# A change to a kernel

A Trainium2 kernel in raw Bass. Each change is traced through the code before it is run; then its result is given, and at the end why.

## The inputs

The reference program's inputs, by name, type and shape:

~~~text
x: float32 [8, 512, 256]
ctx_1024: float32 [8, 512, 256]
mask_Bx1xS2_bf1: bool [8, 1, 512]
L0_xattn_Wk: float32 [256, 256]
L0_xattn_bk: float32 [256]
L0_xattn_Wv: float32 [256, 256]
L0_xattn_bv: float32 [256]
L0_xattn_Wq: float32 [256, 256]
L0_xattn_bq: float32 [256]
L0_xattn_Wo: float32 [256, 256]
L0_xattn_bo: float32 [256]
L0_ffn_ln1_g: float32 [256]
L0_ffn_ln1_b: float32 [256]
L0_ffn_ln2_g: float32 [256]
L0_ffn_ln2_b: float32 [256]
L0_ffn_w_qkv: float32 [256, 768]
L0_ffn_w_o: float32 [256, 256]
L0_ffn_w_gate: float32 [256, 8]
L0_ffn_w1: float32 [8, 256, 1024]
L0_ffn_b1: float32 [8, 1024]
L0_ffn_w2: float32 [8, 1024, 256]
L0_ffn_b2: float32 [8, 256]
L1_xattn_Wq: float32 [256, 256]
L1_xattn_bq: float32 [256]
L1_xattn_Wk: float32 [256, 256]
L1_xattn_bk: float32 [256]
L1_xattn_Wv: float32 [256, 256]
L1_xattn_bv: float32 [256]
L1_ffn_w_gate: int32 [768, 256]
L1_ffn_w_up: int32 [768, 256]
L1_ffn_w_down: int32 [256, 768]
~~~

## The kernel

This version passes the check below. Parts that the changes do not touch are left out, as marked.

~~~python
import math
import numpy as np
import concourse.bass as bass
from concourse import mybir
from contextlib import ExitStack
F32 = mybir.dt.float32
BF16 = mybir.dt.bfloat16
I32 = mybir.dt.int32
U8 = mybir.dt.uint8
U32 = mybir.dt.uint32
F16 = mybir.dt.float16
ALU = mybir.AluOpType
ACT = mybir.ActivationFunctionType
AX = mybir.AxisListType
ds = bass.ds
P = 128
B, S, D = 8, 512, 256
TT = S // P
DC = D // P
# ... lines 20 to 26 left out
E_N, FF = 8, 1024
FC = FF // P
NT = B * TT
TE = 256
CHOSEN = 2
XSCALE = 16.0
TILES = CHOSEN * B * S // TE + E_N - 1
REGION = B * S // TE + 1
XROWS = (E_N * REGION + 1) * TE
EW = 2 * 2 * 2048
WSCALE = 64.0
# ... lines 38 to 42 left out
        self.eng, self.sem, self.n = eng, sem, 0
# ... lines 44 to 50 left out
class Ctx:
    def __init__(self, nc, tag, stack):
        self.nc, self.tag, self.stack, self.sems = nc, tag, stack, []
    def sb(self, name, shape, dt=F32):
        return self.stack.enter_context(self.nc.sbuf_tensor(f"{self.tag}_{name}", shape, dt))
    def ps(self, name, shape, dt=F32):
        return self.stack.enter_context(self.nc.psum_tensor(f"{self.tag}_{name}", shape, dt))
    def sem(self, name):
        self.sems.append(self.stack.enter_context(self.nc.semaphore(f"{self.tag}_{name}")))
        return self.sems[-1]
# ... lines 61 to 67 left out
class Arena:
    def __init__(self, tile, at=0):
        self.tile, self.at = tile, at
    def take(self, shape, dt=F32):
        n = math.prod(shape[1:]) * (1 if dt == F16 else 2)
        ap = self.tile[0:shape[0], self.at:self.at + n]
        self.at += n
        if dt != F16:
            ap = ap.bitcast(dt)
        names = "abcdefg"[:len(shape) - 1]
        if len(names) == 1:
            return ap
        return ap.rearrange(f"p ({' '.join(names)}) -> p {' '.join(names)}",
                            **{n_: k for n_, k in zip(names, shape[1:])})
# ... lines 82 to 124 left out
class Heads:
# ... lines 126 to 128 left out
        self.ident, self.identh = arena.take([P, P]), arena.take([P, P], F16)
        self.idm, self.cmq, self.cmk = (arena.take([P, 3, P], F16) for _ in range(3))
        self.in_ = [stack.enter_context(nc.semaphore(f"heads_in{s}")) for s in range(SLOTS)]
    def load(self, sp, hb, e, qk, mask):
        s, b, blk, at = hb % SLOTS, hb // 2, hb % 2, e * RT
        src = qk[b].rearrange("k r (u d e h) s -> k r u e d (h s)", u=DC, e=2, h=GH)
        for kq, tile, first, mid, second in ((KK, self.k[s], LOW, HD, HIGH), (QQ, self.q[s], HIGH, 2 * HD, LOW)):
            for part, lo, hi in ((first, 0, mid), (second, mid, KROWS)):
                run = src[kq, part, blk, e]
                if hi - lo > HD:
                    run = run.unsqueeze(0).to_broadcast([2, HD, GH * S])
                sp.dma_start(tile[at + lo:at + hi].rearrange("p h n -> p (h n)"), run).then_inc(self.in_[s], 16)
        if mask is not None:
            sp.dma_start(self.k[s][at + KROWS:at + KROWS + 1, :, :],
                         mask[b:b + 1, :].unsqueeze(1).to_broadcast([1, GH, S])).then_inc(self.in_[s], 16)
LOADS0, LOADS1 = 10, 8
FIRST_LOADS = 3
def phase_first(nc, c, w, scr, vall, heads, pk, w16):
# ... lines 147 to 155 left out
    ident = heads.ident
    m8, row = c.sb("m8", [B, S], U8), c.sb("row", [B, S], F16)
    psT = c.ps("psT", [P, DC * S])
    psK, psQ, psV = ([c.ps(f"{n}{k}", [P, S]) for k in range(2)] for n in ("psK", "psQ", "psV"))
# ... lines 160 to 163 left out
     v_free) = (
        c.sem(n) for n in ("set_done", "m_ready", "wh_ready", "wl_ready", "bias_ready", "ch_ready", "ctx_ready",
                           "x_read", "var_ready", "va_ready", "rstd_ready", "nmr_ready", "y_ready", "t_ps",
                           "yh_ready", "yT_ready", "k_ps", "kh_ready", "kl_ready", "q_ps", "qh_ready", "ql_ready",
                           "v_ps", "v_free"))
    QS, KS = WS16 * YS4, WS16
    CONSTS = 7 + SLOTS
    with nc.Block() as block:
        @block.sync
        def _(sp):
            def load(n):
                if n >= 2:
                    sp.wait_ge(y_ready, n - 1)
                sp.dma_start(xin[n % 2][:], scr["x_src"][n].rearrange("(t p) d -> p t d", p=P)
                             ).then_inc(x_in[n % 2], 16)
                if n >= 2:
                    sp.wait_ge(ctx_ready, n - 1)
                sp.dma_start(cin[n % 2][:], scr["c_src"][n].rearrange("(c p) s -> p c s", p=P)
                             ).then_inc(c_in[n % 2], 16)
# ... lines 183 to 358 left out
def phase_second(nc, c, w, scr, vall, oall, xall, norm, heads, pk, w16):
# ... lines 360 to 363 left out
    wo, bo = c.sb("wo", [P, DC, D]), c.sb("bo", [P, D])
    lng, lnb, lnx = c.sb("lng", [P, DC]), c.sb("lnb", [P, DC]), c.sb("lnx", [P, DC, P])
# ... lines 366 to 369 left out
    ident = heads.ident
    psT = c.ps("psT", [P, DC * S])
    psK, psQ, psV = ([c.ps(f"{n}{k}", [P, S]) for k in range(2)] for n in ("psK", "psQ", "psV"))
# ... lines 373 to 376 left out
     q_ps, qh_ready, ql_ready, v_ps, v_free) = (
        c.sem(n) for n in ("set_done", "q_set", "g_ready", "wh_ready", "wl_ready", "bias_ps", "bias_ready",
                           "xb_ready", "o_ready", "xo_ready", "x_read", "var_ready", "va_ready", "rstd_ready",
                           "nmr_ready", "y_ready", "t_ps", "u_ps", "yh_ready", "yT_ready", "k_ps", "kh_ready",
                           "kl_ready", "q_ps", "qh_ready", "ql_ready", "v_ps", "v_free"))
# ... lines 382 to 386 left out
    def psV_count(kind, n, v):
        return 2 * projections.index((kind, n)) + v + 1
    with nc.Block() as block:
        @block.sync
        def _(sp):
            def load(n):
                if n >= 2:
                    sp.wait_ge(xo_ready, 2 * (n - 1))
                sp.dma_start(xin[n % 2][:], scr["x_src"][n].rearrange("(t p) d -> p t d", p=P)
                             ).then_inc(x_in[n % 2], 16)
# ... lines 397 to 564 left out
        def _(pe):
            def psV_free(kind, n, v):
                before = 2 * projections.index((kind, n)) + v - 1
                if before <= 0:
                    return
                done = projections[:(before - 1) // 2 + 1]
                outs = sum(2 for k, _ in done if k == "o")
                own = 1 if before % 2 else 2
                last_kind = done[-1][0]
                if last_kind == "o":
                    pe.wait_ge(xo_ready, outs - 2 + own)
                else:
                    pe.wait_ge(v_free, 2 * len(done) - outs - 2 + own)
# ... lines 578 to 607 left out
            for n in range(B):
                pe.wait_ge(y_ready, n + 1)
                pe.wait_ge(o_ready, min(n + 3, B))
                if n > 0:
                    pe.wait_ge(yT_ready, n)
                transposes(pe, psT, y[n % 2], ident[:]).then_inc(t_ps, 1)
# ... lines 614 to 620 left out
                pe.wait_ge(yT_ready, n + 1)
                project(KK, psK, k_ps, kl_ready)
                for v in range(2):
                    psV_free("v", n, v)
                    tall(pe, psV[v][:, 0:D], yT, w16, VV, 2 * v)
                    tall(pe, psV[v][:, D:2 * D], yT, w16, VV, 2 * v + 1).then_inc(v_ps, 1)
# ... lines 627 to 629 left out
def phase_attention(nc, c, causal, scr, vall, oall, heads, extra, spare, prep):
# ... lines 631 to 633 left out
    K6, Q6, ident, identh, idm, cmq, cmk = (heads.k, heads.q, heads.ident, heads.identh, heads.idm, heads.cmq,
# ... lines 635 to 649 left out
    nrow_in = [c.sem(f"nrow_in{s}") for s in range(2)]
    (s_ps, s_free, e_ps, p_ready, pv_done, nparts_ready, nT_ps, nrow_ready, oT_ready, o_ps, rc_ready,
     on_ready) = (
        c.sem(n) for n in ("s_ps", "s_free", "e_ps", "p_ready", "pv_done", "nparts_ready", "nT_ps",
                           "nrow_ready", "oT_ready", "o_ps", "rc_ready", "on_ready"))
    if causal:
        masked = c.sem("masked")
    else:
        mask_set, pair_ready, prep_own = c.sem("mask_set"), c.sem("pair_ready"), c.sem("prep_own")
        raw_in, pair_out = ([c.sem(f"{n}{p}") for p in range(2)] for n in ("raw_in", "pair_out"))
# ... lines 660 to 684 left out
        return units.index(next(u for u in units if u[0] == t and c4 in u[1]))
# ... lines 686 to 701 left out
    with nc.Block() as block:
        @block.gpsimd
        def _(pool):
            if causal:
                for G in range(G_ALL):
                    for t in range(TT):
                        own = [k for k, u in enumerate(units) if u[0] == t]
# ... lines 709 to 712 left out
                        pool.wait_ge(p_ready, G * NU + own[-1] + 1)
# ... lines 714 to 747 left out
        def _(sp):
# ... lines 749 to 770 left out
            for G in range(G_ALL):
# ... lines 772 to 784 left out
                elif 4 <= G < 12:
                    k, half, part = (G - 4) // 4, (G - 4) // 2 % 2, slice((G - 4) % 2 * 1024, (G - 4) % 2 * 1024 + 1024)
                    sp.dma_start(scr["ew_to"][:, 5, k, half, part], scr["ew"][5, k, :, half, part]
                                 ).then_inc(scr["ew_in"], 16)
# ... lines 789 to 792 left out
        def _(pe):
            def banks_free(use):
                if place[use] < 2:
                    return
                kind, g, p = uses[place[use] - 2]
# ... lines 798 to 894 left out
        def _(act):
            def evacuate(G):
# ... lines 897 to 899 left out
                act.copy(oT[G % 2][:], psO[:]).then_inc(oT_ready, 1)
            def shift_rows(G):
# ... lines 902 to 904 left out
                act.copy(nrow[G % 2][:], psSh[0:4, banks(misc(G - 1)) + 1, 0:S]).then_inc(nrow_ready, 1)
# ... lines 906 to 930 left out
        def _(dve):
            def top(G, p):
# ... lines 933 to 936 left out
                dve.wait_ge(s_ps, G * U + order.index(t) * GH + (GH if i is None else 2 * i + 2))
# ... lines 938 to 944 left out
            def normalise(G):
# ... lines 946 to 950 left out
                dve.tensor_tensor(oall[:, G // NG, :, g * GH * HD:(g + 1) * GH * HD]
# ... lines 952 to 954 left out
                                  .to_broadcast([P, TT, GH, HD]), ALU.mult).then_inc(on_ready, 1)
# ... lines 956 to 965 left out
def scatter_rows(pool, xs, slots, n, t, rows, out):
    for k in range(CHOSEN):
        at = n * TT + t
        pool.indirect_dma_start(xs, bass.IndirectOffsetOnAxis(slots[:, k, at:at + 1], 0), rows[:, t, :], None
                                ).then_inc(out, 16)
def phase_gates(nc, c, w, scr, oall, xall, norm1, ew_to, ew_in, slots, gsel, hist, ones, xs_out, y):
    xres, oT = ([c.sb(f"{n}{p}", [P, TT, D]) for p in range(2)] for n in ("xres", "oT"))
    yT = c.sb("yT", [P, DC, S])
# ... lines 974 to 987 stand in the diff
    slot_f = c.sb("slot_f", [P, CHOSEN, TT])
    psT, psG = c.ps("psT", [P, DC * S]), c.ps("psG", [P, S])
    psL = c.ps("psL", [P, 512])
    psV = [c.ps(f"psV{k}", [P, 2 * D]) for k in range(2)]
# ... lines 992 to 1014 stand in the diff
            for tile, src in consts:
                sp.dma_start(tile[:], src).then_inc(const_in, 16)
            for e in (0, 1, 2, 3, 4):
                for k in range(2):
                    sp.dma_start(ew_to[:, e, k], scr["ew"][e, k]).then_inc(ew_in, 16)
            for e, turned in ((6, B // 2), (7, B)):
                sp.wait_ge(u_ps, turned)
                for k in range(2):
                    sp.dma_start(ew_to[:, e, k], scr["ew"][e, k]).then_inc(ew_in, 16)
        @block.gpsimd
        def _(pool):
            pool.memset(ident[:], 0.0).then_inc(set_done, 1)
            pool.memset(lower[:], 0.0).then_inc(set_done, 1)
            pool.memset(tri[:], 1.0).then_inc(set_done, 1)
            pool.memset(first[:], 0.0).then_inc(set_done, 1)
            pool.wait_ge(set_done, 4)
            pool.affine_select(out=ident[:], in_=ident[:], compare_op=ALU.not_equal, fill=1.0, base=0,
# ... lines 1032 to 1039 left out
            for k in range(CHOSEN):
# ... lines 1041 to 1044 left out
            pool.wait_ge(set_done, N_SET + 1)
            def inverse(n):
                pool.wait_ge(var_ready, n + 1)
# ... lines 1048 to 1054 stand in the diff
                    pool.wait_ge(z_ready, n + 1)
                    pool.wait_ge(slot_ready, n + 1)
                for t in tiles:
                    scatter_rows(pool, scr["xs"], slots, n, t, y[n % 4], xs_out[n % 4])
# ... lines 1059 to 1069 stand in the diff
            link = Chain(dve, own)
            dve.wait_ge(set_done, N_SET + 1)
# ... lines 1072 to 1082 stand in the diff
                dve.wait_ge(stats_done, n + 1)
                for t in range(TT):
                    last = dve.bn_aggr(mv[n % 2][:, t, :], stats[:, t, :])
                last.then_inc(agg_done, 1)
                dve.wait_ge(agg_done, n + 1)
                dve.tensor_scalar(var[:, n], mv[n % 2][:, :, 1], EPS, None, ALU.add).then_inc(var_ready, 1)
# ... lines 1089 to 1092 left out
            def ranks(n):
                dve.wait_ge(l_ps, n + 1)
                dve.tensor_copy(lg[:].rearrange("p t e -> p (t e)"), psL[:, 0:TT * E_N]).then_inc(l_free, 1)
                dve.wait_ge(l_free, n + 1)
                link(dve.tensor_reduce(lmax[:], lg[:], axis=AX.X, op=ALU.max))
                dve.tensor_tensor(ex[:], lg[:], lmax[:, :].unsqueeze(2).to_broadcast([P, TT, E_N]), ALU.subtract
                                  ).then_inc(logit_ready, 1)
# ... lines 1100 to 1108 left out
                if n >= 1:
                    dve.wait_ge(pos_ps, n)
                link(dve.tensor_scalar(sel[:], gate[n % 2][:, :, 1, :], CHOSEN - 0.5, None, ALU.is_lt))
                link(dve.tensor_reduce(part[:], sel[:].rearrange("p t e -> p e t"), axis=AX.X, op=ALU.add))
                dve.tensor_tensor(hist[:, (n + 1) % 2], hist[:, n % 2], part[:], ALU.add).then_inc(hist_ready, 1)
            def weights(n):
                dve.wait_ge(exp_ready, n + 1)
                for t in range(TT):
                    last = dve.scalar_tensor_tensor(out=ex[:, t, :], in0=gate[n % 2][:, t, 1, :],
                                                    scalar=CHOSEN - 0.5, in1=ex[:, t, :], op0=ALU.is_lt,
                                                    op1=ALU.mult)
# ... lines 1120 to 1129 stand in the diff
                         .to_broadcast([P, CHOSEN, TT, E_N]))
                link(dve.tensor_tensor(hot[:], own_rank, which[:], ALU.is_equal))
                dve.wait_ge(pos_ps, n + 1)
                link(dve.tensor_tensor(picked[:], place, hot[:], ALU.mult))
                link(dve.tensor_reduce(slot_f[:], picked[:], axis=AX.X, op=ALU.add))
# ... lines 1135 to 1150 stand in the diff
                if has(k):
# ... lines 1152 to 1159 stand in the diff
                    chosen_gates(k)
        @block.scalar
        def _(act):
# ... lines 1163 to 1169 stand in the diff
                    act.wait_ge(base_ready, n - 1)
                    act.wait_ge(z_ready, n - 1)
                for t in range(TT):
                    last = act.activation(xres[n % 2][:, t, :], xall[:, n, t, :], ACT.Identity,
                                          bias=norm1[:, n, 1, 0, t:t + 1], scale=norm1[:, n, 0, 0, t:t + 1])
                last.then_inc(y1_ready, 1)
            def second_norm(n):
                act.wait_ge(nmr_ready, n + 1)
                if n >= 4:
                    act.wait_ge(xs_out[n % 4], 16 * CHOSEN * TT * (n // 4))
                for t in range(TT):
                    last = act.activation(y[n % 4][:, t, :], xres[n % 2][:, t, :], ACT.Identity,
                                          bias=norm[:, n, 1, t:t + 1], scale=norm[:, n, 0, t:t + 1])
# ... lines 1183 to 1193 stand in the diff
                if has(k + 1):
                    n = k + 1
                    act.wait_ge(tr_ps, n + 1)
                    if n >= 1:
                        act.wait_ge(l_ps, n)
                    for d in range(DC):
                        last = act.activation(yT[:, d, :], psT[:, d * S:(d + 1) * S], ACT.Identity,
                                              bias=lnb[:, d:d + 1], scale=lng[:, d:d + 1])
                    last.then_inc(yT_ready, 1)
                if has(k):
                    act.wait_ge(logit_ready, k + 1)
                    act.activation(ex[:], ex[:], ACT.Exp).then_inc(exp_ready, 1)
                if has(k + 2):
                    second_norm(k + 2)
        @block.tensor
# ... lines 1209 to 1221 stand in the diff
                    pe.matmul(out, ones[:], hist[:, n % 2], start=False, stop=False)
                    for before in range(t):
                        pe.matmul(out, ones[:], sel[:, before], start=False, stop=False)
                    last = pe.matmul(out, tri[:], sel[:, t], start=False, stop=True)
                last.then_inc(pos_ps, 1)
            for k in STEPS:
                n = k + 2
# ... lines 1229 to 1235 stand in the diff
                                last = pe.matmul(psV[v][:, (t % 2) * D:(t % 2 + 1) * D],
# ... lines 1237 to 1249 stand in the diff
                        pe.wait_ge(o_ready, n)
                    transposes(pe, psU, oall[:, n], ident[:]).then_inc(u_ps, 1)
                n = k + 1
                if has(n):
                    pe.wait_ge(z_ready, n + 1)
# ... lines 1255 to 1269 stand in the diff
                    if n >= 1:
                        pe.wait_ge(l_free, n)
                    for t in range(TT):
                        for d in range(DC):
                            last = pe.matmul(psL[:, t * E_N:(t + 1) * E_N], yT[:, d, t * P:(t + 1) * P], wg[:, d, :],
                                             start=d == 0, stop=d == DC - 1)
                    last.then_inc(l_ps, 1)
                if has(k):
                    positions(k)
def phase_experts(nc, c, scr, ew_to, ew_in, slots, hist, ones, xs_out, ys_tile, last_rows):
    moving = Arena(ys_tile)
    xt = [moving.take([P, 2, D]) for p in range(2)]
    xf = [moving.take([P, DC, TE]) for p in range(2)]
    hf = moving.take([P, FC, TE])
# ... lines 1284 to 1289 stand in the diff
    tile_i, tile_f = c.sb("tile_i", [P, TILES], I32), c.sb("tile_f", [P, TILES])
    regions = c.sb("regions", [P, E_N])
# ... lines 1292 to 1303 stand in the diff
    zero = hl[0][:].rearrange("p r f t -> p (r f t)")[:, 0:4 * D].bitcast(F32)
    psX = [c.ps(f"psX{p}", [P, DC * TE]) for p in range(2)]
    psH = [c.ps(f"psH{k}", [P, 2, TE]) for k in range(4)]
    psY = [c.ps(f"psY{k}", [P, 512]) for k in range(2)]
    FP = FC // 2
    (const_in, const_ready, set_done, cnt_ps, tail_ready, map_ready, zero_out, own,
     x_ps, xf_ready, xh_ready, x_ready, h_ps, h_free, hl_ready, y_ps, y_free) = (
# ... lines 1311 to 1317 stand in the diff
            body(s, s)
        with eng.Fori(1, TILES // 2) as i:
            for q in range(2):
                body(i * 2 + q, q)
        if TILES % 2:
            body(TILES - 1, 0)
    def zero_rows(eng, at):
        eng.dma_start(scr["xs"][ds(at, TE)].rearrange("(p h) d -> p (h d)", h=2), zero).then_inc(zero_out, 16)
    with nc.Block() as block:
        @block.sync
        def _(sp):
            sp.dma_start(lng[:], scr["g"]).then_inc(const_in, 16)
            sp.dma_start(lnb[:], scr["b"]).then_inc(const_in, 16)
# ... lines 1331 to 1335 left out
            for p in range(4):
                sp.wait_ge(xs_out[p], 16 * CHOSEN * TT * (B // 4))
            sp.wait_ge(zero_out, 16 * (E_N + 1))
            sp.wait_ge(map_ready, 2)
            def load(s, q):
                e = sp.value_load(emap[0:1, ds(s, 1)], min_val=0, max_val=E_N - 1)
                at = sp.value_load(in_row[0:1, ds(s, 1)], min_val=0, max_val=E_N * REGION * TE)
                if not (isinstance(s, int) and s < 2):
                    sp.wait_ge(x_ps, s - 1)
                    sp.wait_ge(h_free, (s - 1) * FC + 8)
# ... lines 1346 to 1359 stand in the diff
            for q in range(2):
                sp.wait_ge(y_out[q], 16 * ((TILES + 1 - q) // 2))
        @block.gpsimd
        def _(pool):
            pool.iota(grid_i[:], pattern=[[TE, NM]], base=0, channel_multiplier=0).then_inc(set_done, 1)
            pool.iota(tile_i[:], pattern=[[1, TILES]], base=0, channel_multiplier=0).then_inc(set_done, 1)
# ... lines 1366 to 1368 left out
            pool.memset(ident[:], 0.0).then_inc(set_done, 1)
# ... lines 1370 to 1378 left out
        def _(dve):
# ... lines 1380 to 1412 left out
            for p in range(4):
                dve.wait_ge(xs_out[p], 16 * CHOSEN * TT * (B // 4))
            link(dve.tensor_copy(slots[:].rearrange("p k n -> p (k n)"), slot_f[:]))
            dve.wait_ge(const_in, 32)
            dve.tensor_scalar(lng[:], lng[:], XSCALE, None, ALU.mult).then_inc(const_ready, 1)
            dve.tensor_scalar(lnb[:], lnb[:], XSCALE, None, ALU.mult).then_inc(const_ready, 1)
# ... lines 1419 to 1421 left out
                dve.tensor_tensor(xT[q][:, LOW], xf[q][:], xT[q][:, HIGH], ALU.subtract).then_inc(x_ready, 1)
            def out_tile(s, q):
# ... lines 1424 to 1431 stand in the diff
            def body(s, q):
                if not (isinstance(s, int) and s < 2):
                    dve.wait_ge(y_ps, s - 1)
                for f in range(FP):
                    two = slice(2 * f, 2 * f + 2)
                    dve.wait_ge(h_free, s * FC + 2 * f + 2 + 8)
                    link(dve.tensor_copy(hl[q][:, 0, two, :], hf[:, two, :]))
                    dve.tensor_tensor(hl[q][:, 1, two, :], hf[:, two, :], hl[q][:, 0, two, :], ALU.subtract
# ... lines 1440 to 1449 left out
        def _(act):
# ... lines 1451 to 1456 left out
            def transposed(s, q):
# ... lines 1458 to 1466 left out
                act.copy(xT[q][:, HIGH], xf[q][:]).then_inc(xh_ready, 1)
            transposed(0, 0)
            def body(s, q):
                for f in range(FC):
# ... lines 1471 to 1473 left out
                    act.activation(hf[:, f, :], psH[f // 2][:, f % 2, :], ACT.Gelu_apprx_tanh, bias=b1[q][:, f:f + 1],
                                   scale=1.0 / (WSCALE * XSCALE)).then_inc(h_free, 1)
# ... lines 1476 to 1479 left out
        def _(pe):
            pe.matmul(psY[0][:, 0:E_N], ones[:], hist[:, B % 2], start=True, stop=True).then_inc(cnt_ps, 1)
            pe.wait_ge(set_done, N_SET)
            def transpose(s, q):
                pe.wait_ge(xt_in[q], (s - q) * 16 + 32)
                if not (isinstance(s, int) and s < 2):
                    pe.wait_ge(xf_ready, s - 1)
                for ch in range(DC):
                    for h in range(2):
                        last = pe.transpose(psX[q][:, ch * TE + h * P:ch * TE + (h + 1) * P],
                                            xt[q][:, h, ch * P:(ch + 1) * P], ident[:])
                last.then_inc(x_ps, 1)
# ... lines 1492 to 1521 left out
            def body(s, q):
                pe.wait_ge(x_ready, s + 1)
                e = expert_of(s)
                if not (isinstance(s, int) and s == 0):
                    before = expert_of(s - 1)
# ... lines 1527 to 1539 left out
def phase_last(nc, c, w, scr, xall, slots, gsel):
# ... lines 1541 to 1570 left out
    top, nmax, tot, rec = (c.sb(n, [P, TT]) for n in ("top", "nmax", "tot", "rec"))
    psT = c.ps("psT", [P, 4 * S], F16)
    psG = [c.ps(f"psG{k}", [P, S]) for k in range(2)]
    psU = [c.ps(f"psU{k}", [P, S]) for k in range(2)]
    psB = [c.ps(f"psB{k}", [P, S]) for k in range(2)]
    const_in, wk_in, wqv_in, wffn_in = (c.sem(n) for n in ("const_in", "wk_in", "wqv_in", "wffn_in"))
    x_in, c_in, yg_in, x_out = ([c.sem(f"{n}{p}") for p in range(2)] for n in ("x_in", "c_in", "yg_in", "x_out"))
    t_ps, g_ps, u_ps, b_ps = (c.sem(n) for n in ("t_ps", "g_ps", "u_ps", "b_ps"))
    t_free, exp_done, ph_ready, kqh_ready, ctxh_ready, vh_ready, yah_ready, yfh_ready, silu_done, hh_ready = (
        c.sem(n) for n in ("t_free", "exp_done", "ph_ready", "kqh_ready", "ctxh_ready", "vh_ready", "yah_ready",
                           "yfh_ready", "silu_done", "hh_ready"))
    max_ready, pl_ready, kq_ready, ctx_ready, v_ready, ya_ready, yf_ready, hl_ready = (
        c.sem(n) for n in ("max_ready", "pl_ready", "kq_ready", "ctx_ready", "v_ready", "ya_ready", "yf_ready",
                           "hl_ready"))
    vf_ready, yaf_ready, yff_ready, h_ready, b_free, x_used, yg_used, xo_ready = (
        c.sem(n) for n in ("vf_ready", "yaf_ready", "yff_ready", "h_ready", "b_free", "x_used",
                           "yg_used", "xo_ready"))
    set_done, bias_ready, var_ready, rstd_ready, dve_own, pool_own = (
        c.sem(n) for n in ("set_done", "bias_ready", "var_ready", "rstd_ready", "dve_own", "pool_own"))
# ... lines 1590 to 1624 left out
    with nc.Block() as block:
        @block.sync
        def _(sp):
# ... lines 1628 to 1632 left out
            def load_x(n, par):
                if not is_(n, 0, 1):
                    sp.wait_ge(x_used, n - 1)
                sp.dma_start(xin[par][:].rearrange("p t d -> p (t d)"),
                             xall[:, ds(n, 1)].rearrange("p o t d -> p (o t d)")).then_inc(x_in[par], 16)
            load_c(0, 0)
            sp.dma_start(wk[:].rearrange("p r c d -> p r (c d)"), scr["lw"][1]).then_inc(wk_in, 16)
# ... lines 1640 to 1642 left out
            for k, tile in ((2, wv), (0, wq)):
                sp.dma_start(tile[:].rearrange("p r c d -> p r (c d)"), scr["lw"][k]).then_inc(wqv_in, 16)
            load_c(1, 1)
            load_x(1, 1)
            for k, tile in enumerate((wgate, wup, wdown)):
                sp.dma_start(tile[:].rearrange("p r c d -> p r (c d)"), scr["lf"][k]).then_inc(wffn_in, 16)
# ... lines 1649 to 1660 left out
        def _(pool):
# ... lines 1662 to 1677 left out
            def deviations(k):
                pool.wait_ge(var_ready, k + 1)
                pool.tensor_tensor(var[:], mv[:, :, 1], eps[:], ALU.add).then_inc(pool_own, 1)
# ... lines 1681 to 1691 left out
        def _(dve):
# ... lines 1693 to 1714 left out
            def combine(n, par, k):
                if k == 0:
                    dve.wait_ge(x_in[par], (n - par) * 8 + 16)
                    dve.wait_ge(yg_in[par], (n - par) * (8 * CHOSEN * TT) + 16 * CHOSEN * TT)
# ... lines 1719 to 1746 left out
            def values(n):
                for t in range(TT):
                    dve.wait_ge(b_ps, b_val(n) + t + 1)
                    dve.tensor_tensor(vf[:, t, :], psB[t % 2][:, 0:D], bv[:], ALU.add).then_inc(b_free, 1)
# ... lines 1751 to 1774 left out
            def attended(n, par):
# ... lines 1776 to 1778 left out
                for t in range(TT):
                    dve.wait_ge(b_ps, b_att(n) + t + 1)
                    dve.scalar_tensor_tensor(out=x3[par][:, t, :], in0=psB[t % 2][:, 0:D], scalar=rec[:, t:t + 1],
                                             in1=xin[par][:, t, :], op0=ALU.mult, op1=ALU.add).then_inc(b_free, 1)
# ... lines 1783 to 1791 left out
            def down(m, par, tiles):
                if 0 in tiles:
                    dve.wait_ge(x_out[par], (m - par) * 8)
                for t in tiles:
                    dve.wait_ge(b_ps, b_down(m) + t + 1)
                    dve.scalar_tensor_tensor(out=xo[par][:, t, :], in0=psB[t % 2][:, 0:D], scalar=SCALE2 / IS / HS,
                                             in1=x3[par][:, t, :], op0=ALU.mult, op1=ALU.add).then_inc(b_free, 1)
# ... lines 1799 to 1860 left out
        def _(act):
# ... lines 1862 to 1864 left out
            def context_high(n, par):
# ... lines 1866 to 1868 left out
                act.copy(flat(ctx[par][:, 0]), flat(cin[par][:])).then_inc(ctxh_ready, 1)
# ... lines 1870 to 1881 left out
            def values_high(n, par):
                act.wait_ge(vf_ready, n + 1)
                act.copy(flat(vv[par][:, 0]), flat(vf[:])).then_inc(vh_ready, 1)
            def transposed(unit):
                act.wait_ge(t_ps, unit + 1)
                act.copy(yT[:].rearrange("p r c s -> p (r c s)"), psT[:]).then_inc(t_free, 1)
# ... lines 1888 to 1894 left out
            def exponential(n, t):
# ... lines 1896 to 1898 left out
                act.activation(pr[:, t, :], psU[t % 2][:], ACT.Exp, bias=nmax[:, t:t + 1], scale=1.0 / (QS * KS),
                               accum_out=tot[:, t:t + 1]).then_inc(exp_done, 1)
            def prob_high(n, t):
# ... lines 1902 to 1904 left out
                act.copy(pp[:, 0, t, :], pr[:, t, :]).then_inc(ph_ready, 1)
# ... lines 1906 to 1920 left out
            def hidden_high(m, f):
# ... lines 1922 to 1924 left out
                act.copy(hT[:, 0, f, :], hf[:, f % 2, :]).then_inc(hh_ready, 1)
# ... lines 1926 to 1984 left out
        def _(pe):
# ... lines 1986 to 2003 left out
            def keys(n, par):
                pe.wait_ge(ctx_ready, n + 1)
                for u in range(DC):
                    if not is_(n, 0):
                        pe.wait_ge(kq_ready, n * 4 - 1 + u)
                    wide(psG[u], wk, u, ctx[par]).then_inc(g_ps, 1)
            def queries(n):
                pe.wait_ge(t_free, t_att(n) + 1)
                for u in range(DC):
# ... lines 2013 to 2016 left out
                    wide(psG[u], wq, u, yT).then_inc(g_ps, 1)
# ... lines 2018 to 2022 left out
            def transpose(parts, unit, ready, count):
                pe.wait_ge(ready, count)
                if not is_(unit, 0):
                    pe.wait_ge(t_free, unit)
                for r in range(2):
                    for d in range(DC):
                        for t in range(TT):
                            at = (r * DC + d) * S + t * P
                            last = pe.transpose(psT[:, at:at + P], parts[:, r, t, d * P:(d + 1) * P], identh[:])
                last.then_inc(t_ps, 1)
# ... lines 2033 to 2056 left out
            def gate_up(m, f):
# ... lines 2058 to 2067 left out
                wide(psG[f % 2], wgate, f, yT).then_inc(g_ps, 1)
# ... lines 2069 to 2115 left out
def build(nc, a, out):
    def scratch(name, shape, dt=F32):
# ... lines 2118 to 2120 left out
    xs = scratch("xs", [XROWS, D])
    ys = scratch("ys", [TILES * TE, D])
    ew = scratch("ew", [E_N, 2, P, 2, 2048], F16)
    lw, lf = scratch("lw", [3, P, 2, DC * D], F16), scratch("lf", [3, P, 2, DC * F2], F16)
    def chunks(ap):
        return ap.rearrange("(c p) n -> p c n", p=P)
# ... lines 2127 to 2131 left out
    def phase(tag, run, *args):
        with ExitStack() as stack:
            c = Ctx(nc, tag, stack)
            run(nc, c, *args)
            c.clear()
            nc.all_engine_barrier(sem_only=tag == "t2")
    with ExitStack() as kept:
        xall = kept.enter_context(nc.sbuf_tensor("xall", [P, B, TT, D], F32))
        norm1 = kept.enter_context(nc.sbuf_tensor("norm1", [P, B, 2, 2, TT], F32))
        slots = kept.enter_context(nc.sbuf_tensor("slots", [P, CHOSEN, NT], U32))
        gsel = kept.enter_context(nc.sbuf_tensor("gsel", [P, CHOSEN, NT], F32))
        hist = kept.enter_context(nc.sbuf_tensor("hist", [P, 2, E_N], BF16))
        ones = kept.enter_context(nc.sbuf_tensor("ones", [P, P], BF16))
        ew_in = kept.enter_context(nc.semaphore("ew_in"))
        xs_out = [kept.enter_context(nc.semaphore(f"xs_out{p}")) for p in range(4)]
        with ExitStack() as walled:
# ... lines 2148 to 2163 left out
            phase("t1", phase_second,
                  {"wk": chunks(a["wk1"]), "wq": chunks(a["wq1"]), "wv": chunks(a["wv1"]), "wo": chunks(a["wo0"]),
                   "bo": a["bo0"].partition_broadcast(P), "lng": a["g1"], "lnb": a["be1"]},
                  {"x_src": a["x"], "qk": qk1}, vall, oall, xall, norm1, heads, pk, w16)
            phase("a1", phase_attention, True, {"qk": qk1, "mask": None, "ew": ew, "ew_to": ew_to, "ew_in": ew_in},
                  vall, oall, heads, Arena(wall, arena.at), None, None)
            y_tile = walled.enter_context(nc.sbuf_tensor("rows", [P, 4 * TT * D * 2], F16))
# ... lines 2171 to 2179 stand in the diff
              {"ctxT": a["ctxT"], "y": ys, "lw": lw, "lf": lf, "out": out}, xall, slots, gsel)
def kernel(**inputs):
    import concourse.bacc as bacc
# ... lines 2183 to 2207 left out
    for name, v in arrays.items():
        feed[f"in_{name}"] = np.ascontiguousarray(v)
        args[name] = nc.dram_tensor(f"in_{name}", v.shape, mybir.dt.from_np(v.dtype), kind="ExternalInput").ap()
# ... lines 2211 to 2213 left out
~~~

## The check

Each version is built for the chip and then run in the instruction-level simulator with its race detector on. The run must end, and the outputs must be finite and agree with the reference within bounds. A version can fail by a data race, a semaphore race, a deadlock, NaN or inf, wrong values, a read of memory that it has not written, or a refusal by the build. The simulator fills memory that was never written with NaN and refuses most reads of bytes that still belong to an earlier tile. The race detector takes semaphore waits and drains, with what follows from them, as order. Queue order serves between TensorE's matmuls and transposes, except in the row-tile case below; on another engine it does not order a compute instruction's write after an earlier compute instruction's read, whatever the distance. It also counts as data races, when nothing orders them, two engines on one PSUM bank and 32-partition quadrant, reads included; two matmuls from different row tiles of one tiling mode into one bank and quadrant; and two Pool instructions in which different Q7 cores both read or both write the same 16 partitions, the cores being counted from each operand's start partition. A wait on an engine's compute instruction covers its earlier compute instructions. Most reads of SBUF or PSUM bytes last written under another tensor's name are refused, padding included.

## Change 1, to the kernel above

~~~diff
--- before.py
+++ after.py
@@ -974,14 +974,13 @@
     stats, mv = c.sb("stats", [P, TT, 6]), [c.sb(f"mv{p}", [P, TT, 2]) for p in range(2)]
     power, var, norm = c.sb("power", [P, TT]), c.sb("var", [P, B, TT]), c.sb("norm", [P, B, 2, TT])
     ident = c.sb("ident", [P, P])
-    wo, wg, b2 = c.sb("wo", [P, DC, D]), c.sb("wg", [P, DC, E_N]), c.sb("b2", [E_N, D])
+    wo, wg = c.sb("wo", [P, DC, D]), c.sb("wg", [P, DC, E_N])
     lng, lnb = c.sb("lng", [P, DC]), c.sb("lnb", [P, DC])
     lg, ex = c.sb("lg", [P, TT, E_N]), c.sb("ex", [P, TT, E_N])
     lmax, tot = c.sb("lmax", [P, TT]), c.sb("tot", [P, TT])
     gt, eq = c.sb("gt", [P, TT, E_N, E_N]), c.sb("eq", [P, TT, E_N, E_N])
     lower = c.sb("lower", [P, E_N, E_N])
     gate = [c.sb(f"gate{p}", [P, TT, 2, E_N]) for p in range(2)]
-    gT = c.sb("gT", [E_N, S])
     tri, sel, first = c.sb("tri", [P, P], BF16), c.sb("sel", [P, TT, E_N], BF16), c.sb("first", [P, E_N], BF16)
     part = c.sb("part", [P, E_N])
     which, hot, picked = (c.sb(n, [P, CHOSEN, TT, E_N]) for n in ("which", "hot", "picked"))
@@ -992,23 +991,17 @@
     psU = c.ps("psU", [P, DC * S])
     const_in, set_done = c.sem("const_in"), c.sem("set_done")
     (u_ps, o_ready, y1_ready, v_ps, v_free, stats_done, agg_done, var_ready, rstd_ready, nmr_ready, z_ready,
-     base_ready, tr_ps, yT_ready, l_ps, l_free, logit_ready, exp_ready,
-     gates_ready, gT_ps, gT_ready, hist_ready, pos_ps, slot_ready, own) = (
+     base_ready, tr_ps, yT_ready, l_ps, l_free, logit_ready, exp_ready, hist_ready, pos_ps, slot_ready, own) = (
         c.sem(n) for n in ("u_ps", "o_ready", "y1_ready", "v_ps", "v_free", "stats_done", "agg_done", "var_ready",
                            "rstd_ready", "nmr_ready", "z_ready", "base_ready", "tr_ps", "yT_ready", "l_ps",
-                           "l_free", "logit_ready", "exp_ready", "gates_ready", "gT_ps", "gT_ready",
-                           "hist_ready", "pos_ps", "slot_ready", "own"))
-    consts = ((wo, w["wo"]), (wg, w["wg"]), (lng, w["lng"]), (lnb, w["lnb"]), (b2, w["b2"]))
+                           "l_free", "logit_ready", "exp_ready", "hist_ready", "pos_ps", "slot_ready", "own"))
+    consts = ((wo, w["wo"]), (wg, w["wg"]), (lng, w["lng"]), (lnb, w["lnb"]))
     N_SET = 12
     def has(n):
         return 0 <= n < B
-    STEPS = range(-3, B + 1)
-    products = []
-    for k in STEPS:
-        products += [("o", k + 2)] if has(k + 2) else []
-        products += [("b", k - 1)] if has(k - 1) else []
-    def psV_count(kind, n, v):
-        return 2 * products.index((kind, n)) + v + 1
+    STEPS = range(-3, B)
+    def psV_count(n, v):
+        return 2 * n + v + 1
     with nc.Block(no_gpsimd_drain=True) as block:
         @block.sync
         def _(sp):
@@ -1048,7 +1041,7 @@
                 pool.tensor_tensor(norm[:, n, 0], var[:, n], power[:], ALU.pow).then_inc(rstd_ready, 1)
             def base(n):
                 pool.wait_ge(y1_ready, n + 1)
-                pool.wait_ge(v_free, psV_count("o", n, 1))
+                pool.wait_ge(v_free, psV_count(n, 1))
                 pool.tensor_tensor(xall[:, n], xres[n % 2][:], xall[:, n], ALU.add).then_inc(base_ready, 1)
             def scatter(n, tiles):
                 if 0 in tiles:
@@ -1059,11 +1052,11 @@
             for k in STEPS:
                 if has(k + 2):
                     inverse(k + 2)
-                if has(k - 1) and k < B:
+                if has(k - 1):
                     scatter(k - 1, (0, 1))
                 if has(k + 2):
                     base(k + 2)
-                if has(k - 1) and k < B:
+                if has(k - 1):
                     scatter(k - 1, (2, 3))
         @block.vector
         def _(dve):
@@ -1072,11 +1065,11 @@
             def front(n):
                 dve.wait_ge(y1_ready, n + 1)
                 for v in range(2):
-                    dve.wait_ge(v_ps, psV_count("o", n, v))
+                    dve.wait_ge(v_ps, psV_count(n, v))
                     dve.tensor_tensor(xres[n % 2][:, 2 * v:2 * v + 2, :].rearrange("p t d -> p (t d)"), psV[v][:],
                                       xres[n % 2][:, 2 * v:2 * v + 2, :].rearrange("p t d -> p (t d)"), ALU.add
                                       ).then_inc(v_free, 1)
-                dve.wait_ge(v_free, psV_count("o", n, 1))
+                dve.wait_ge(v_free, psV_count(n, 1))
                 for t in range(TT):
                     last = dve.bn_stats(stats[:, t, :], xres[n % 2][:, t, :])
                 last.then_inc(stats_done, 1)
@@ -1120,10 +1113,8 @@
                 link(last)
                 link(dve.tensor_reduce(tot[:], ex[:], axis=AX.X, op=ALU.add))
                 link(dve.reciprocal(tot[:], tot[:]))
-                if n >= 2:
-                    dve.wait_ge(gT_ps, n - 1)
-                dve.tensor_tensor(gate[n % 2][:, :, 0, :], ex[:], tot[:, :].unsqueeze(2).to_broadcast([P, TT, E_N]),
-                                  ALU.mult).then_inc(gates_ready, 1)
+                link(dve.tensor_tensor(gate[n % 2][:, :, 0, :], ex[:],
+                                       tot[:, :].unsqueeze(2).to_broadcast([P, TT, E_N]), ALU.mult))
             def places(n):
                 own_rank = gate[n % 2][:, :, 1, :].unsqueeze(1).to_broadcast([P, CHOSEN, TT, E_N])
                 place = (psG[:, 0:TT * E_N].rearrange("p (t e) -> p t e", e=E_N).unsqueeze(1)
@@ -1135,16 +1126,8 @@
                 dve.tensor_copy(slots[:, :, n * TT:(n + 1) * TT], slot_f[:]).then_inc(slot_ready, 1)
             def chosen_gates(n):
                 own_gate = gate[n % 2][:, :, 0, :].unsqueeze(1).to_broadcast([P, CHOSEN, TT, E_N])
-                dve.wait_ge(gates_ready, n + 1)
                 link(dve.tensor_tensor(picked[:], own_gate, hot[:], ALU.mult))
                 link(dve.tensor_reduce(gsel[:, :, n * TT:(n + 1) * TT], picked[:], axis=AX.X, op=ALU.add))
-            def add_b2(n):
-                dve.wait_ge(base_ready, n + 1)
-                for v in range(2):
-                    dve.wait_ge(v_ps, psV_count("b", n, v))
-                    dve.tensor_tensor(xall[:, n, 2 * v:2 * v + 2, :].rearrange("p t d -> p (t d)"), psV[v][:],
-                                      xall[:, n, 2 * v:2 * v + 2, :].rearrange("p t d -> p (t d)"), ALU.add
-                                      ).then_inc(v_free, 1)
             for k in STEPS:
                 if has(k + 2):
                     front(k + 2)
@@ -1152,8 +1135,6 @@
                     ranks(k)
                 if has(k + 2):
                     offset(k + 2)
-                if has(k - 1):
-                    add_b2(k - 1)
                 if has(k):
                     weights(k)
                     places(k)
@@ -1163,7 +1144,7 @@
             def turned(n):
                 act.wait_ge(u_ps, n + 1)
                 if n >= 2:
-                    act.wait_ge(v_ps, psV_count("o", n - 2, 1))
+                    act.wait_ge(v_ps, psV_count(n - 2, 1))
                 act.copy(oT[n % 2][:].rearrange("p t d -> p (t d)"), psU[:]).then_inc(o_ready, 1)
             def first_norm(n):
                 if n >= 2:
@@ -1183,11 +1164,6 @@
                 last.then_inc(z_ready, 1)
             act.wait_ge(const_in, 16 * len(consts))
             for k in STEPS:
-                if has(k - 1):
-                    act.wait_ge(gT_ps, k)
-                    if k >= 2:
-                        act.wait_ge(v_ps, psV_count("b", k - 2, 1))
-                    act.copy(gT[:], psG[0:E_N, :]).then_inc(gT_ready, 1)
                 if has(k + 3):
                     turned(k + 3)
                     first_norm(k + 3)
@@ -1209,13 +1185,12 @@
         def _(pe):
             pe.wait_ge(const_in, 16 * len(consts))
             pe.wait_ge(set_done, N_SET + 1)
-            def psV_free(kind, n, v):
-                before = psV_count(kind, n, v) - 2
-                if before > 0:
-                    pe.wait_ge(v_free, before)
+            def psV_free(n, v):
+                if n > 0:
+                    pe.wait_ge(v_free, psV_count(n, v) - 2)
             def positions(n):
                 pe.wait_ge(hist_ready, n + 1)
-                pe.wait_ge(gT_ready, n)
+                pe.wait_ge(slot_ready, n)
                 for t in range(TT):
                     out = psG[:, t * E_N:(t + 1) * E_N]
                     pe.matmul(out, ones[:], first[:], start=True, stop=False)
@@ -1229,7 +1204,7 @@
                 if has(n):
                     pe.wait_ge(o_ready, n + 1)
                     for v in range(2):
-                        psV_free("o", n, v)
+                        psV_free(n, v)
                         for t in (2 * v, 2 * v + 1):
                             for d in range(DC):
                                 at = d * S + t * P
@@ -1237,13 +1212,6 @@
                                                  oT[n % 2][:].rearrange("p t d -> p (t d)")[:, at:at + P],
                                                  wo[:, d, :], start=d == 0, stop=d == DC - 1)
                         last.then_inc(v_ps, 1)
-                n = k - 1
-                if has(n):
-                    pe.wait_ge(gates_ready, n + 1)
-                    pe.wait_ge(slot_ready, n + 1)
-                    for t in range(TT):
-                        last = pe.transpose(psG[0:E_N, t * P:(t + 1) * P], gate[n % 2][:, t, 0, :], ident[:])
-                    last.then_inc(gT_ps, 1)
                 n = k + 3
                 if has(n):
                     if n >= 1:
@@ -1255,15 +1223,6 @@
                     if n >= 1:
                         pe.wait_ge(yT_ready, n)
                     transposes(pe, psT, y[n % 4], ident[:]).then_inc(tr_ps, 1)
-                n = k - 1
-                if has(n):
-                    pe.wait_ge(gT_ready, n + 1)
-                    for v in range(2):
-                        psV_free("b", n, v)
-                        for t in (2 * v, 2 * v + 1):
-                            last = pe.matmul(psV[v][:, (t % 2) * D:(t % 2 + 1) * D], gT[:, t * P:(t + 1) * P], b2[:],
-                                             start=True, stop=True)
-                        last.then_inc(v_ps, 1)
                 n = k + 1
                 if has(n):
                     pe.wait_ge(yT_ready, n + 1)
@@ -1284,6 +1243,7 @@
     hl = [c.sb(f"hl{p}", [P, 2, FC, TE], F16) for p in range(2)]
     xT = [c.sb(f"xT{p}", [P, 2, DC, TE], F16) for p in range(2)]
     yo = [c.sb(f"yo{p}", [P, 2, D]) for p in range(2)]
+    b2 = [c.sb(f"b2_{p}", [P, D]) for p in range(2)]
     b1 = [c.sb(f"b1_{p}", [P, FC]) for p in range(2)]
     NM = B * S // TE
     grid_i, grid = c.sb("grid_i", [P, NM], I32), c.sb("grid", [P, NM])
@@ -1292,12 +1252,11 @@
     count, ntile, more = c.sb("count", [P, E_N]), c.sb("ntile", [P, E_N]), c.sb("more", [P, E_N])
     tail_f, tail = c.sb("tail_f", [P, E_N]), c.sb("tail", [P, E_N], I32)
     cmp = c.sb("cmp", [P, E_N, NM])
-    cmp2, cmp3 = (c.sb(n, [P, TILES, E_N]) for n in ("cmp2", "cmp3"))
+    early = Arena(hl[1][:].rearrange("p r f t -> p (r f t)"))
+    beyond, cmp2, cmp3 = (early.take(shape) for shape in ([P, CHOSEN * NT, E_N - 1], [P, TILES, E_N], [P, TILES, E_N]))
     ends = [c.sb(f"ends{k}", [P, E_N]) for k in range(2)]
     emap_f, emap = c.sb("emap_f", [P, TILES]), c.sb("emap", [P, TILES], I32)
     row_f, in_row, slot_f = c.sb("row_f", [P, TILES]), c.sb("in_row", [P, TILES], I32), c.sb("slot_f", [P, CHOSEN * NT])
-    beyond = (hl[1][:].rearrange("p r f t -> p (r f t)")[:, 0:2 * CHOSEN * NT * (E_N - 1)].bitcast(F32)
-              .rearrange("p (n e) -> p n e", e=E_N - 1))
     moved = c.sb("moved", [P, CHOSEN * NT])
     lng, lnb = c.sb("lng", [P, DC]), c.sb("lnb", [P, DC])
     ident = c.sb("ident", [P, P])
@@ -1311,7 +1270,7 @@
         c.sem(n) for n in ("const_in", "const_ready", "set_done", "cnt_ps", "tail_ready", "map_ready", "zero_out",
                            "own", "x_ps", "xf_ready", "xh_ready", "x_ready", "h_ps", "h_free", "hl_ready",
                            "y_ps", "y_free"))
-    xt_in, y_out = ([c.sem(f"{n}{p}") for p in range(2)] for n in ("xt_in", "y_out"))
+    xt_in, b2_in, y_out = ([c.sem(f"{n}{p}") for p in range(2)] for n in ("xt_in", "b2_in", "y_out"))
     N_SET = 8
     def tiles(eng, body):
         for s in range(2):
@@ -1346,14 +1305,16 @@
                 sp.dma_start(b1[q][:], scr["b1"][ds(e, 1)].rearrange("o p f -> p (o f)")).then_inc(xt_in[q], 16)
                 sp.dma_start(xt[q][:], scr["xs"][ds(at, TE)].rearrange("(h p) c -> p h c", p=P)
                              ).then_inc(xt_in[q], 16)
+                return e
             def store(s, q):
                 sp.wait_ge(y_free, s + 2)
                 sp.dma_start(scr["ys"][ds(s * TE, TE)].rearrange("(h p) d -> p h d", p=P), yo[q][:]
                              ).then_inc(y_out[q], 16)
             def body(s, q):
-                load(s, q)
+                e = load(s, q)
                 if not (isinstance(s, int) and s < 2):
                     store(s - 2, q)
+                sp.dma_start(b2[q][:], scr["b2"][ds(e, 1)].to_broadcast([P, D])).then_inc(b2_in[q], 16)
             tiles(sp, body)
             store(TILES - 2, TILES % 2)
             store(TILES - 1, 1 - TILES % 2)
@@ -1424,8 +1385,10 @@
                 dve.wait_ge(y_ps, s + 1)
                 if not (isinstance(s, int) and s < 2):
                     dve.wait_ge(y_out[q], (s - q) * 8)
-                dve.tensor_scalar(yo[q][:, 0, :], psY[0][:, 0:D], 1.0 / WSCALE, None, ALU.mult)
-                dve.tensor_scalar(yo[q][:, 1, :], psY[1][:, 0:D], 1.0 / WSCALE, None, ALU.mult)
+                dve.wait_ge(b2_in[q], (s - q) * 8 + 16)
+                for h in range(2):
+                    dve.scalar_tensor_tensor(out=yo[q][:, h, :], in0=psY[h][:, 0:D], scalar=1.0 / WSCALE, in1=b2[q][:],
+                                             op0=ALU.mult, op1=ALU.add)
                 dve.drain().then_inc(y_free, 1)
             dve.sem_inc(y_free, 1)
             x_low(0, 0)
@@ -2171,9 +2134,10 @@
             y_arena = Arena(y_tile)
             y = [y_arena.take([P, TT, D]) for _ in range(4)]
             phase("t2", phase_gates,
-                  {"wo": chunks(a["wo1"]), "lng": a["g2"], "lnb": a["be2"], "wg": chunks(a["wg"]), "b2": a["b2"]},
+                  {"wo": chunks(a["wo1"]), "lng": a["g2"], "lnb": a["be2"], "wg": chunks(a["wg"])},
                   {"xs": xs, "ew": ew}, oall, xall, norm1, ew_to, ew_in, slots, gsel, hist, ones, xs_out, y)
-            phase("ex", phase_experts, {"b1": a["b1"], "g": a["g2"], "b": a["be2"], "xs": xs, "ys": ys},
+            phase("ex", phase_experts, {"b1": a["b1"], "b2": a["b2"], "g": a["g2"], "b": a["be2"], "xs": xs,
+                                       "ys": ys},
                   ew_to, ew_in, slots, hist, ones, xs_out, y_tile, y[(B - 1) % 4])
         phase("la", phase_last,
               {"bq": a["bq2"], "bk": a["bk2"], "bv": a["bv2"].partition_broadcast(P)},
~~~

### Trace

1. The hunks in order.
   - phase_gates tensors: `b2` and `gT` go.
   - phase_gates semaphores: `gates_ready`, `gT_ps`, `gT_ready` go; `consts` drops to 4; `STEPS` ends at k=7; `psV_count(n, v)` becomes 2n+v+1.
   - Pool: `base` uses the new count; scatter's guard loses `k < B`.
   - DVE: `front` uses the new count; the gate product is linked; `add_b2` goes.
   - ACT: the `gT` copy out of psG goes.
   - PE: the gate transposes into psG and the b2 products into psV go; `positions` waits on `slot_ready`.
   - phase_experts: `b2[2]` and `b2_in[2]` appear; `cmp2`, `cmp3` move into `hl[1]`, where `beyond` already was; SP loads a b2 row per tile; `out_tile` adds it.
   - build: `b2` moves from t2's arguments to ex's.

2. Arithmetic. Formerly each token's xall gained the sum of gate × b2. Now each ys row is psY/64 + b2[e], and gsel weights the rows later. `gate[..., 0, :]` is `ex` masked to the chosen two and divided by `tot`; gsel picks those same two values. Unchosen experts had weight 0. The sums agree.

3. psV. Products for n write psV[v] after `v_free >= psV_count(n, v) - 2` = 2n+v-1. For n=1 v=0 that is 1, the first add of front(0); for v=1 it is 2. For n=7 v=1 it is 14, the second add of front(6). `v_ps` rises twice per n, so front(7) waits for 15 and 16. `base(7)` waits `v_free >= 16`, both adds of front(7). `turned(n)` waits `v_ps >= 2(n-2)+2`, the last product reading oT of that parity. All counts agree.

4. psG. Does positions(n) overwrite psG while DVE reads it? It waits `slot_ready >= n`, raised by the slots copy ending places(n-1). The psG read there is `link(dve.tensor_tensor(picked[:], place, ...))`, earlier on DVE, and a wait covers earlier instructions. For n=0 the wait is 0 and nobody has read psG. For n=7 it is 7, from places(6). DVE then waits `pos_ps >= n+1` before reading. No cycle: positions(n) needs DVE step n-1 and ranks(n), and ranks(n) waits for the `l_ps` and, for n >= 1, the `pos_ps` that PE raises in step n-1.

5. Gate, ex, picked. `gate[n%2][..., 0, :]` was read by PE, hence `wait_ge(gT_ps, n - 1)`. The remaining reader is `chosen_gates` on DVE, whose product is linked, so weights(n) writes after chosen_gates(n-2) has finished. The removed `gates_ready` wait is replaced by `link` around the gate product; Chain's body is left out, but the code uses link for dependent DVE pairs throughout. That also orders its reads of `ex` and `tot` before ranks(n+1) writes `ex`. `picked` has linked neighbours on both sides.

6. Scatter. Formerly k=8 was excluded, so the last scatter in t2 was n=6. Now k ends at 7: still n=6. Rows 7 go to ex through `y[(B - 1) % 4]`, unchanged. `has(k-1)` alone gives the same set.

7. Waits lost with add_b2. `dve.wait_ge(base_ready, n + 1)` was the wait that reached 8. ACT's `act.wait_ge(base_ready, n - 1)` reaches 6 at n=7. So the finishes of base(6) and base(7) on Pool now have no explicit reader in t2, whose block is `nc.Block(no_gpsimd_drain=True)`. Can base(7), reading xres[1] and incrementing `base_ready`, still be open when semaphores are cleared or ex reuses xres bytes?
   - After base(7) Pool issues scatter(4, (2,3)), scatter(5) and scatter(6), then enters block end.
   - Scatter(6) waits `z_ready` 7 and `slot_ready` 7, neither of which proves base(7) finished.
   - If the barrier's signal comes from a Pool instruction, a wait on it covers base(7) where that is a compute instruction, under the check's rule that a wait on a compute instruction covers earlier compute instructions. The PSUM page of the Trainium skill warns that on silicon a sequencer-only increment is no completion signal.
   - The bodies of `clear` and the block exit are not printed, so this stays a risk and not a fault shown.

8. The bytes base(7) writes. xall[:, 7] is next read in phase_last, after the ex phase and its ordinary barrier. ACT's read of xall precedes base through `y1_ready`. Dropping add_b2 leaves a single final writer per n. `slot_ready` 8 also loses PE's wait, but later DVE links follow it.

9. Arena in hl[1]. hl[1] holds 2·8·256 = 4096 fp16 elements per partition. `beyond` takes 64·7·2 = 896; TILES = 39, so cmp2 and cmp3 take 39·8·2 = 624 each; end 2144. The slices do not overlap, and `take` slices the fp16 AP, then bitcasts, as the old `beyond` did. Everything bears hl[1]'s name. Does DVE body(1, 1) overwrite cmp2 too early? It waits `h_free` for tile 1; ACT's work there follows SP's loads, which follow `map_ready >= 2`, and the tile map is built from these scratches. The exact uses of cmp2 and cmp3 are left out. `zero` sits in hl[0], elsewhere.

10. b2 loads. Tiles run s=0, 1, then Fori(1, 19) gives 2..37, then 38 with q=0. The source `[ds(e,1)]` is [1, 256] broadcast to [128, 256], a repeated DRAM source into all partitions, which the DMA page allows; the destination names each element once. `e` comes from `value_load` and is still live in the same body. The old t2 tile [E_N, D] gives the row width.
    - Overwrite of b2[q] at s=2: store(0, 0) waits `y_free >= 2`. `dve.sem_inc` gives 1 and out_tile(0)'s drain gives 2, so the reads are done.
    - At s=20: 20 needs out_tile(18). At s=38: 38 needs out_tile(36). The DMA is issued on SP after that wait.

11. b2_in counts. DVE waits `(s - q) * 8 + 16`: s=0 gives 16, s=1 gives 16, s=2 gives 16+16 = 32, s=38 gives 320 = 20 loads of 16. Parity 1 ends at s=37: 304 = 19 loads. Two loads in flight on one semaphore? The next load waits on out_tile(s), which is behind this very wait. No mixed count.

12. Deadlock through the new wait. out_tile(s) needs SP body(s) past store(s-2), which needs out_tile(s-2), whose b2 was issued two bodies earlier. SP body(s+1) comes after b2(s), and out_tile(s) needs load(s+1) from it, which stands before store(s-1) and waits only for `x_ps` and `h_free` counts of tile s-1. From there the chain runs backward.

13. Operand rules. `scalar_tensor_tensor` on DVE has one PSUM input, psY[h], one SBUF input, b2[q], an immediate scalar and an SBUF output. All start at partition 0. The final `dve.drain()` covers both halves before `y_free`. `yo` is still guarded by `y_out`.

14. Space. Ex gains two 1 KiB b2 tiles and loses cmp2 and cmp3 at 1248 bytes each; t2 shrinks. The semaphore count in ex rises by two.

15. Weighing. Counts, b2 ordering and arithmetic hold. The riskiest new access is the DMA into b2[q], closed by `sp.wait_ge(y_free, s + 2)` inside store(s-2). The open point is base(7) at the undrained end of t2, which could be a semaphore race or a data race if the block exit gives Pool no order; nothing printed shows that it does so. The forecast is a pass, with that reservation.

Verdict before the run: it passes the check (chance of passing: 63 in 100).

### Result

The version failed with a semaphore race.

~~~text
SemaphoreRace: SP (I-16104) clears semaphore 227:t2_base_ready from 8 to 0 but is not ordered after these increments of it, which may then land after it:
  Pool (I-14843) (incremented it to 8)
~~~

## Trying a fix

Step 7 found it as an open risk: Pool I-14843 is the add of `base(7)`, raising `t2_base_ready` to 8, and SP I-16104 clears it. A repair can have one engine wait for 8 before the block ends; DVE, which lost that wait with `add_b2`, takes it.

~~~diff
--- before.py
+++ after.py
@@ -1140,4 +1140,5 @@
                     places(k)
                     chosen_gates(k)
+            dve.wait_ge(base_ready, B)
         @block.scalar
         def _(act):
~~~

After its last step DVE waits for all eight increments, so its arrival at the block end, and SP's clear behind that, follow `base(7)`, as do later reuses of `xres`. `base(7)` needs `y1_ready` 8 and `v_free` 16, both due earlier than DVE's new wait, so no cycle arises. `slot_ready` 8 is DVE's own and later linked work follows it. What remains is a fault hidden in the expert phase, such as the scratch in `hl[1]`, whose uses are partly left out. Chance of passing: 86 in 100.

The patched version passed the check.

The run confirms that the wait on DVE cures the fault (not run on a chip). It adds no order beyond what the clear needs, and keeps the whole change. It gives up only DVE's reaching the block end before `base(7)` is done. That SP's clear comes behind DVE's arrival rests on a block exit left out of print, as the forecast does not say. A wait on Pool after its loop would likely serve too.

## Why change 1 failed

The deciding rule is the message's: a clear must be ordered after every earlier increment of its semaphore, which may otherwise land after it. Before the change `dve.wait_ge(base_ready, n + 1)` met it at n=7. ACT's remaining `act.wait_ge(base_ready, n - 1)` asks for at most 6.

Chip harm is unclear. By the Trainium skill's page "GPSIMD Engine Reference", completion gates only what waits on the semaphore, so a late increment could leave 1 behind; no run shows one.

The trace in hindsight. Step 7 reached the place and then let it go. It leaned on a condition, "If the barrier's signal comes from a Pool instruction, a wait on it covers base(7)". No printed line meets that condition, and the one printed barrier, `nc.all_engine_barrier(sem_only=tag == "t2")`, comes after `c.clear()`.

The false step is the forecast of a pass in step 15, which let this open point count as order. The flag `no_gpsimd_drain=True`, by its name, gives up Pool's drain at the block exit, so before its semaphore is cleared each increment on a Pool compute instruction needs a wait of its own, a later increment on a Pool compute instruction that is waited for, or another drain of Pool. After `base(7)` the printed Pool code issues only scatters, which are DMAs and not compute instructions, so their `xs_out` increments do not stand in for one on a compute instruction. The patched version gives the last increment a wait on DVE.

Step 7 also put `base(6)` beside `base(7)`. The message names only the last increment, so `base(6)` is likely covered by a wait on the later `rstd_ready` increment of `inverse(7)`. Step 15 then ranked the b2 DMA as the riskiest access, though its count closes. The recounts in steps 3, 9, 10 and 11 hold.

To carry over. When a change deletes the consumer that waited for a semaphore's final value, check that the last increment is still ordered before the clear, by a wait on it, by a wait on a later increment on a compute instruction of the same engine, or by a drain, above all for Pool in a block built with `no_gpsimd_drain=True`.
